# A change to a kernel

A Trainium2 kernel in raw Bass. Each change is traced through the code before it is run; then its result is given, and at the end why.

## The inputs

From the reference program:

~~~python
kernel_name = 'mk_adaln_d1_jaxref_r2_370ba4'
~~~

The reference program's inputs, by name, type and shape:

~~~text
L0_attn_x: float32 [8, 2048, 512]
L0_attn_time_decay: float32 [512]
L0_attn_time_first: float32 [512]
L0_attn_Wk: float32 [512, 512]
L0_attn_Wv: float32 [512, 512]
L0_attn_Wr: float32 [512, 512]
L0_attn_Wo: float32 [512, 512]
L0_attn_ln_gamma: float32 [512]
L0_attn_ln_beta: float32 [512]
L0_ffn_router_w0: float32 [512, 32]
L0_ffn_wg0: float32 [32, 512, 256]
L0_ffn_wu0: float32 [32, 512, 256]
L0_ffn_wd0: float32 [32, 256, 512]
L0_ffn_router_w1: float32 [512, 32]
L0_ffn_wg1: float32 [32, 512, 256]
L0_ffn_wu1: float32 [32, 512, 256]
L0_ffn_wd1: float32 [32, 256, 512]
L0_c: float32 [8, 512]
L0_wmod: float32 [512, 3072]
~~~

## The kernel

This version passes the check below. Parts that the changes do not touch are left out, as marked.

~~~python
from contextlib import ExitStack
import concourse.bass as bass
import concourse.mybir as mybir
P = 128
F32 = mybir.dt.float32
F32R = mybir.dt.float32r
BF16 = mybir.dt.bfloat16
U32 = mybir.dt.uint32
ALU = mybir.AluOpType
ACT = mybir.ActivationFunctionType
AX_X = mybir.AxisListType.X
EPS = 1e-5
# ... lines 13 to 16 left out
CA1, SA, CB1, SB, GA, GBH = range(6)
# ... lines 18 to 28 left out
    for sem, value in waits:
# ... lines 30 to 66 left out
def build(nc, x, vec, wkvr, wo, rw, wex, cT, wmod, out):
    B, T, C = x.shape
# ... lines 69 to 77 left out
    TILES = 2 * N // P + E
    SLOTS = G * TILES
    COLS = -(-SLOTS // P)
    assert SPB == 4 and KC == 4 and C == BANK and TILES % 8 == 0 and N % P == 0 and E == B * 4
    assert GROUPS * SPB % NBANK == 0 and SPLITS == 6 * 6 and WROW == 6 * 512
    xf = x.rearrange("b t c -> (b t) c")
    mod_d = nc.dram_tensor("mod_d", (B, 6 * C), F32, kind="Internal").ap()
    h2g_d = nc.dram_tensor("h2g_d", (N + 2 * P, 2 * C), F32, kind="Internal").ap()
    list_d = nc.dram_tensor("list_d", ((ROWS + 1) * P, 2), F32, kind="Internal").ap()
    wsp_d = nc.dram_tensor("wsp_d", (GE * P, 2 * WROW), F32, kind="Internal").ap()
    with ExitStack() as whole:
        ident = whole.enter_context(nc.sbuf_tensor("ident", [P, P], F32))
        ps = whole.enter_context(nc.psum_tensor("ps", [P, NBANK, BANK], F32))
        base = whole.enter_context(nc.sbuf_tensor("base", [P, GE], F32))
        first_entry = whole.enter_context(nc.sbuf_tensor("first_entry", [P, GE], F32))
        slot = whole.enter_context(nc.sbuf_tensor("slot", [P, COLS], U32))
        sidx = whole.enter_context(nc.sbuf_tensor("sidx", [P, 2, TJ * G * 2], U32))
        pairs = whole.enter_context(nc.sbuf_tensor("pairs", [P, 2, TJ * G * 2, 2], F32))
        with nc.cleanup_on_exit():
            stage_a(nc, locals())
        stage_c(nc, locals())
def stage_a(nc, L):
    B, KC, GE, E, G, C = L["B"], L["KC"], L["GE"], L["E"], L["G"], L["C"]
    N, wex, out = L["N"], L["wex"], L["out"]
    ps, ident, base, first_entry = L["ps"], L["ident"], L["base"], L["first_entry"]
    sidx, pairs = L["sidx"], L["pairs"]
    xf, mod_d, h2g_d, list_d, wsp_d = L["xf"], L["mod_d"], L["h2g_d"], L["list_d"], L["wsp_d"]
    ROWS = L["ROWS"]
    R = TJ * G
    with ExitStack() as ctx:
        def sb(name, shape, dt=F32):
            return ctx.enter_context(nc.sbuf_tensor(name, shape, dt))
        def sem(name):
            return nc.alloc_semaphore(name)
        xin = sb("xin", [P, 4, TJ, C])
        hb = sb("hb", [P, TJ, C])
        h2T = sb("h2T", [P, KC, TT])
        xTh = sb("xTh", [P, KC, TT], F32R)
        xTl = sb("xTl", [P, KC, TT], F32R)
        wTh = sb("wTh", [P, 3, KC, C], F32R)
        wTl = sb("wTl", [P, 3, KC, C], F32R)
        woh = sb("woh", [P, KC, C], F32R)
        wol = sb("wol", [P, KC, C], F32R)
        pw = sb("pw", [P, KC, TT])
        gs = sb("gs", [P, KC, 4])
        cs = sb("cs", [P, 2, TT + 1])
        cr = sb("cr", [P, KC])
        sg = sb("sg", [P, 2, TT])
        aa = sb("aa", [P, 2, TT])
        sTh = sb("sTh", [P, KC, TT], F32R)
        sTl = sb("sTl", [P, KC, TT], F32R)
        h2 = sb("h2", [P, TJ, C])
        sraw = sb("sraw", [P, 4, C])
        shigh = sb("shigh", [P, 4, C], F32R)
        rws = sb("rws", [P, KC, GE])
        lgt = sb("lgt", [P, R, E])
        m8 = sb("m8", [P, R, 8])
        i8 = sb("i8", [P, R, 8], U32)
        ixf = sb("ixf", [P, R, 2])
        nm = sb("nm", [P, R])
        d2 = sb("d2", [P, R])
        e2 = sb("e2", [P, R])
        den = sb("den", [P, R])
        hit = sb("hit", [P, 2, R, E])
        hits = sb("hits", [P, TJ, GE], BF16)
        qq = sb("qq", [P, TJ, GE])
        slf = sb("slf", [P, 2, R])
        mod = sb("mod", [P, 5, C])
        iota = sb("iota", [P, E])
        ones = sb("ones", [P, 1])
        tri = sb("tri", [P, P], BF16)
        oneb = sb("oneb", [P, P], BF16)
        bias = sb("bias", [P, 3, KC])
        tdc = sb("tdc", [P, KC])
        tfc = sb("tfc", [P, KC])
        gmc = sb("gmc", [P, KC])
        btc = sb("btc", [P, KC])
        half = sb("half", [P, TJ])
        stf, mvf, vaf, rsf = sb("stf", [P, TJ, 6]), sb("mvf", [P, TJ, 3]), sb("vaf", [P, TJ]), sb("rsf", [P, TJ])
        nmg = sb("nmg", [P, TJ])
# ... lines 158 to 168 stand in the diff
        proj_done = sem("proj_done")
        backT_done = sem("backT_done")
        logit_done = sem("logit_done")
        frontT_done = sem("frontT_done")
        out_done = sem("out_done")
        rank_done = sem("rank_done")
        k_biased = sem("k_biased")
        r_sig = sem("r_sig")
        s_hi = sem("s_hi")
        h2T_copied = sem("h2T_copied")
        lg_copied = sem("lg_copied")
        x_hi = sem("x_hi")
        stg_hi = sem("stg_hi")
        exped = sem("exped")
        z_ready = sem("z_ready")
        s_ready, s_split = sem("s_ready"), sem("s_split")
        f_rstd, g_rstd, b_rstd = sem("f_rstd"), sem("g_rstd"), sem("b_rstd")
        f_stats, f_aggr, f_var = sem("f_stats"), sem("f_aggr"), sem("f_var")
        h_half, h_ready = sem("h_half"), sem("h_ready")
        g_stats, g_aggr, g_var = sem("g_stats"), sem("g_aggr"), sem("g_var")
        g_nm = sem("g_nm")
        x_split = sem("x_split")
        kv_ready, carry, wk_ready, scan = sem("kv_ready"), sem("carry"), sem("wk_ready"), sem("scan")
        carried = sem("carried")
        wkv_ready = sem("wkv_ready")
        x1_ready = sem("x1_ready")
        b_stats, b_aggr, b_var = sem("b_stats"), sem("b_aggr"), sem("b_var")
        h2_half, h2_ready = sem("h2_half"), sem("h2_ready")
        top_max, top_idx = sem("top_max"), sem("top_idx")
        top_kept, idx_f, hit_ready, hits_ready = sem("top_kept"), sem("idx_f"), sem("hit_ready"), sem("hits_ready")
        rank_read, base_moved, at_hit, at_sum = sem("rank_read"), sem("base_moved"), sem("at_hit"), sem("at_sum")
        slot_ready, id_ready, w_ready = sem("slot_ready"), sem("id_ready"), sem("w_ready")
        wo_scaled = sem("wo_scaled")
        low_pool, low_dve = sem("low_pool"), sem("low_dve")
        def low_of(j):
            return low_dve if j % PER_STEP in DVE_LOW else low_pool
        def bank(s, q):
            return ps[:, (s * GROUPS + q) % NBANK, :]
        def worked(n, q):
            if n < 0:
                return n == -1 and FRONTT <= q < FRONTT + KC
            behind = 2 if q == RANK else 1 if OUTP <= q < RANK or BACKT <= q < BACKT + KC or q == LOGIT else 0
            return n - behind >= 0 and n - behind < 4 * B
        def bank_free(pe, b, s, q):
            at = s * GROUPS + q - NBANK
            while isinstance(b, int) and at > -GROUPS and not worked(4 * b + at // GROUPS, at % GROUPS):
                at -= NBANK
            s0, q0 = at // GROUPS, at % GROUPS
            if q0 == LOGIT:
                who, m, v, s0 = lg_copied, 1, 1, s0 - 1
            elif BACKT <= q0 < BACKT + KC:
                who, m, v, s0 = h2T_copied, 4, q0 - BACKT + 1, s0 - 1
            elif q0 >= FRONTT:
                who, m, v, s0 = x_split, 4, q0 - FRONTT + 1, s0 + 1
            elif q0 == RANK:
                who, m, v, s0 = base_moved, 1, 1, s0 - 2
            elif OUTP <= q0 < RANK:
                who, m, v, s0 = x1_ready, 4, q0 - OUTP + 1, s0 - 1
            else:
                dc = next(i for i in range(KC) if q0 in PROJ[i])
                who, m, v = (scan, wkv_ready, r_sig)[PROJ[dc].index(q0)], 4, dc + 1
            wait(pe, who, cnt(b, s0, m, v))
        block = ctx.enter_context(nc.Block())
        @block.sync
        def _(sp):
            def load_x(b, s):
                row = (b * (4 * TT) + s * TT) if s < 4 else ((b + 1) % B) * (4 * TT) + (s - 4) * TT
                gate(sp, (x1_out, cnt(b, s - 4, 16, 16)), (h2_half, cnt(b, s - 4, 4, 4)))
                sp.dma_start(xin[:, s % 4], xf[bass.ds(row, TT), :].rearrange("(j p) c -> p j c", p=P)
                             ).then_inc(x_in[s % 4], 16)
            def store_x1(b, s):
                wait(sp, x1_ready, cnt(b, s, 4, 4))
                row = b * (4 * TT) + s * TT
                sp.dma_start(out[bass.ds(row, TT), :].rearrange("(j p) c -> p j c", p=P), xin[:, s % 4]
                             ).then_inc(x1_out, 16)
            def store_h2(b, s):
                gate(sp, (h2_ready, cnt(b, s, 4, 4)))
                row = b * (4 * TT) + s * TT
                sp.dma_start(h2g_d[bass.ds(row, TT), 0:C].rearrange("(j p) c -> p j c", p=P), h2[:]
                             ).then_inc(h2_out, 16)
            def spread_gate(b, part):
                sp.dma_start(h2g_d[bass.ds(b * (4 * TT) + part * P, P), C:2 * C],
                             mod_d[bass.ds(b, 1), GBH * C:(GBH + 1) * C].to_broadcast([P, C])
                             ).then_inc(gb_out, 16)
            def load_mod(b, first, n, sem_):
                sp.dma_start(mod[:, first:first + n, :].rearrange("p r c -> p (r c)"),
                             mod_d[bass.ds(b, 1), first * C:(first + n) * C].to_broadcast([P, n * C])
                             ).then_inc(sem_, 16)
            def split_at(b, j):
                e, part = split_no(j) // 6, split_no(j) % 6
                if e < 4:
                    return wex[0], bass.ds(b * (4 * P) + e * P, P), bass.ds(b * (4 * P) + e * P, P), part
                return wex[1], bass.ds(b * (2 * P) + (e - 4) * P, P), bass.ds(b * (2 * P) + (E + e - 4) * P, P), part
            def stage_out(b, j):
                wait(sp, low_of(j), lows(b, j))
                if j not in WO_PART:
                    _, _, rows, part = split_at(b, j)
                    for col, tile in zip(PARTS[part], (shigh[:, j % 4].bitcast(F32), sraw[:, j % 4])):
                        sp.dma_start(wsp_d[rows, col:col + C], tile).then_inc(stg_out[j % 4], 16)
            def stage_in(b, j):
                at = b
                if j >= JOBS:
                    b, j, at = b + 1, j - JOBS, (b + 1) % B
                gate(sp, (low_of(j - 4), lows(b, j - 4)), (stg_out[j % 4], jout(b, j - 4)))
                if j in WO_PART:
                    k = WO_PART[j]
                    sp.dma_start(sraw[:, j % 4], L["wo"][k * P:(k + 1) * P, :]).then_inc(stg_in[j % 4], 16)
                else:
                    src, rows, _, part = split_at(at, j)
                    sp.dma_start(sraw[:, j % 4], src[rows, part * C:(part + 1) * C]).then_inc(stg_in[j % 4], 16)
            def step(b, s, first):
                def turn(i):
                    j = s * PER_STEP + i
                    if i % 2 == 0 and i < 8:
                        spread_gate(b, s * 4 + i // 2)
                    if not (first and j == 0):
                        stage_out(b - 1 if j == 0 else b, (j - 1) % JOBS)
                    stage_in(b, j + 2)
                turn(0)
                load_x(b, s + 2)
                turn(1)
                turn(2)
                if s == 2:
                    gate(sp, (wo_scaled, 4 * b + 4), (h_ready, cnt(b, 3, 4, 4)))
                    load_mod((b + 1) % B, CA1, 2, modf_in)
                    load_mod((b + 1) % B, GA, 1, ga_in)
                turn(3)
                turn(4)
                if not (first and s == 0):
                    store_x1(b, s - 1)
                    store_h2(b, s - 1)
                if s == 0 and not first:
                    wait(sp, h2_ready, cnt(b, -1, 4, 4))
                    load_mod(b, CB1, 2, modb_in)
                for i in range(5, PER_STEP):
# ... lines 304 to 311 stand in the diff
                step(0, s, True)
            with sp.Fori(1, B) as b:
                for s in range(4):
                    step(b, s, False)
            store_x1(B, -1)
            store_h2(B, -1)
            stage_out(B - 1, JOBS - 1)
            sp.wait_ge(x1_out, 16 * 4 * B)
            sp.wait_ge(h2_out, 16 * 4 * B)
            sp.wait_ge(gb_out, 16 * 16 * B)
            for i in range(4):
                sp.wait_ge(stg_out[i], 32 * SPLITS // 4 * B)
            for par in range(2):
                sp.wait_ge(x_in[par], 16 * (B + 1))
                sp.wait_ge(x_in[2 + par], 16 * B)
            sp.wait_ge(modf_in, 16 * (B + 1))
            sp.wait_ge(ga_in, 16 * (B + 1))
            for i in range(4):
                sp.wait_ge(stg_in[i], 16 * (JOBS // 4 * B + (i < 2)))
        @block.tensor
        def _(pe):
            def split3(o, lh, ll, rh, rl, first, last):
                nc.tensor.matmul(o, lh, rh, start=first, stop=False)
                nc.tensor.matmul(o, lh, rl, start=False, stop=False)
                return nc.tensor.matmul(o, ll, rh, start=False, stop=last)
            def project(b, s, dc, parts=(0, 1, 2)):
                d = slice(dc * P, (dc + 1) * P)
                for w in parts:
                    q = PROJ[dc][w]
                    bank_free(pe, b, s, q)
                    for k in range(KC):
                        if dc == 0 and w == 0:
                            pe.wait_ge(x_split, cnt(b, s, 4, k + 1))
                        last = split3(bank(s, q), wTh[:, w, k, d], wTl[:, w, k, d],
                                      xTh[:, k, :], xTl[:, k, :], k == 0, k == KC - 1)
                    last.then_inc(proj_done, 1)
            def back(b, s):
                pe.wait_ge(h2_ready, cnt(b, s - 1, 4, 4))
                for k in range(KC):
                    bank_free(pe, b, s, BACKT + k)
                    for j in range(TJ):
                        last = nc.tensor.transpose(bank(s, BACKT + k)[:, j * P:(j + 1) * P],
                                                   h2[:, j, k * P:(k + 1) * P], ident[:])
                    last.then_inc(backT_done, 1)
            def logits(b, s):
                bank_free(pe, b, s, LOGIT)
                pe.wait_ge(h2T_copied, cnt(b, s - 1, 4, 4))
                for j in range(TJ):
                    for k in range(KC):
                        last = nc.tensor.matmul(bank(s, LOGIT)[:, j * GE:(j + 1) * GE],
                                                h2T[:, k, j * P:(j + 1) * P], rws[:, k, :],
                                                start=(k == 0), stop=(k == KC - 1))
                last.then_inc(logit_done, 1)
            def front(b, s):
                pe.wait_ge(z_ready, cnt(b, s + 1, 4, 4))
                for k in range(KC):
                    bank_free(pe, b, s, FRONTT + k)
                    for j in range(TJ):
                        last = nc.tensor.transpose(bank(s, FRONTT + k)[:, j * P:(j + 1) * P],
                                                   hb[:, j, k * P:(k + 1) * P], ident[:])
                    last.then_inc(frontT_done, 1)
            def output(b, s):
                pe.wait_ge(s_split, cnt(b, s - 1, 4, 4))
                if s == 1:
                    pe.wait_ge(low_of(3), lows(b, 3))
                    pe.wait_ge(low_of(5), lows(b, 5))
                for j in range(TJ):
                    t = slice(j * P, (j + 1) * P)
                    bank_free(pe, b, s, OUTP + j)
                    for k in range(KC):
                        last = split3(bank(s, OUTP + j), sTh[:, k, t], sTl[:, k, t],
                                      woh[:, k, :], wol[:, k, :], k == 0, k == KC - 1)
                    last.then_inc(out_done, 1)
            def ranks(b, s):
                bank_free(pe, b, s, RANK)
                pe.wait_ge(hits_ready, cnt(b, s - 2, 1, 1))
                o = bank(s, RANK)
                for j in range(TJ):
                    for i in range(j):
                        nc.tensor.matmul(o[:, j * GE:(j + 1) * GE], oneb[:], hits[:, i, :], start=(i == 0), stop=False)
# ... lines 392 to 422 left out
        def _(act):
# ... lines 424 to 439 left out
            def stage_hi(b, j):
# ... lines 441 to 445 left out
                else:
                    dst = shigh[:, j % 4]
                nc.scalar.copy(dst, sraw[:, j % 4]).then_inc(stg_hi, 1)
# ... lines 449 to 456 left out
            def turned(b, s):
                for k in range(KC):
                    act.wait_ge(backT_done, cnt(b, s - 1, 4, k + 1))
                    wait(act, logit_done, cnt(b, s - 2, 1, 1))
                    if k == 0 and isinstance(b, int) and b == 0 and s == 1:
                        act.wait_ge(listed, 32)
# ... lines 463 to 478 left out
            def step(b, s, first):
# ... lines 480 to 496 left out
                if back_too:
                    turned(b, s)
# ... lines 499 to 520 left out
            turned(B, 0)
# ... lines 522 to 524 left out
        def _(pool):
# ... lines 526 to 534 left out
            def scale_wo(b, j):
                if WO_PART[j] == 0:
                    pool.wait_ge(ga_in, (b + 1) * 16 if isinstance(b, int) else b * 16 + 16)
                pool.wait_ge(stg_in[j % 4], jin(b, j))
                nc.gpsimd.tensor_tensor(sraw[:, j % 4], sraw[:, j % 4], mod[:, GA, :], ALU.mult).then_inc(wo_scaled, 1)
            def stage_lo(b, j):
# ... lines 541 to 543 left out
                else:
                    dst, high = sraw[:, j % 4].bitcast(F32R), shigh[:, j % 4]
                nc.gpsimd.tensor_tensor(dst, sraw[:, j % 4], high.bitcast(F32), ALU.subtract).then_inc(low_pool, 1)
# ... lines 547 to 554 left out
            def scatter(b, s, first, last):
                if first == 0:
                    if isinstance(b, int) and b == 0 and s == 0:
                        pool.wait_ge(listed, 32)
# ... lines 559 to 611 left out
        def _(dve):
            V = nc.vector
            def norm_front(b, s, part):
                u = s % 4
                if part == 0:
                    dve.wait_ge(x_in[u], 16 * (b + s // 4 + 1) if isinstance(b, int) else b * 16 + (s // 4 + 1) * 16)
# ... lines 618 to 627 left out
                elif part == 1:
                    if s % 4 == 0:
                        row = b + s // 4
                        dve.wait_ge(modf_in, 16 * (row + 1) if isinstance(b, int) else b * 16 + (s // 4 + 1) * 16)
                    wait(dve, frontT_done, cnt(b, s - 1, 4, 4))
                    for j in range(TJ):
                        V.scalar_tensor_tensor(out=hb[:, j, :], in0=xin[:, u, j, :], scalar=mvf[:, j, 0:1],
                                               in1=mod[:, CA1, :], op0=ALU.subtract, op1=ALU.mult).then_inc(h_half, 1)
                elif part == 2:
                    dve.wait_ge(f_rstd, cnt(b, s, 1, 1))
                    for j in range(TJ):
                        dve.wait_ge(h_half, cnt(b, s, 4, j + 1))
                        V.scalar_tensor_tensor(out=hb[:, j, :], in0=hb[:, j, :], scalar=rsf[:, j:j + 1],
                                               in1=mod[:, SA, :], op0=ALU.mult, op1=ALU.add).then_inc(h_ready, 1)
# ... lines 642 to 662 left out
            def chunk(b, s, dc):
# ... lines 664 to 679 left out
                V.tensor_tensor_scan(cs[:, dc % 2, 1:TT + 1], ones[:, 0:1].to_broadcast([P, TT]), wk,
# ... lines 681 to 700 left out
            def modulate(b, s):
                if s == 0:
                    dve.wait_ge(modb_in, (b + 1) * 16 if isinstance(b, int) else b * 16 + 16)
                wait(dve, h2_out, cnt(b, s - 1, 16, 16))
                wait(dve, backT_done, cnt(b, s - 1, 4, 4))
                for j in range(TJ):
                    V.scalar_tensor_tensor(out=h2[:, j, :], in0=xin[:, s % 4, j, :], scalar=mvb[:, j, 0:1],
                                           in1=mod[:, CB1, :], op0=ALU.subtract, op1=ALU.mult).then_inc(h2_half, 1)
                dve.wait_ge(b_rstd, cnt(b, s, 1, 1))
                for j in range(TJ):
                    dve.wait_ge(h2_half, cnt(b, s, 4, j + 1))
                    V.scalar_tensor_tensor(out=h2[:, j, :], in0=h2[:, j, :], scalar=rsb[:, j:j + 1],
                                           in1=mod[:, SB, :], op0=ALU.mult, op1=ALU.add).then_inc(h2_ready, 1)
            def stage_lo(b, j):
                dve.wait_ge(stg_hi, jn(b, j, 1, 1))
                if j in WO_PART:
                    dst, high = wol[:, WO_PART[j], :], woh[:, WO_PART[j], :]
                else:
                    dst, high = sraw[:, j % 4].bitcast(F32R), shigh[:, j % 4]
                V.tensor_tensor(dst, sraw[:, j % 4], high.bitcast(F32), ALU.subtract).then_inc(low_dve, 1)
            def topk(b, s):
                for r in range(R):
                    if r == 0:
                        gate(dve, (lg_copied, cnt(b, s, 1, 1)),
                             (top_idx, cnt(b, s - 1, 8, 8)), (top_kept, cnt(b, s - 1, 2, 2)))
                    V.max(m8[:, r, :], lgt[:, r, :]).then_inc(top_max, 1)
                for r in range(R):
                    gate(dve, (top_max, cnt(b, s, 8, r + 1)), (idx_f, cnt(b, s - 1, 1, 1)))
                    V.max_index(i8[:, r, :], m8[:, r, :], lgt[:, r, :]).then_inc(top_idx, 1)
                wait(dve, exped, cnt(b, s - 1, 9, 9))
                V.tensor_scalar(nm[:], m8[:, :, 0], -1.0, None, ALU.mult).then_inc(top_kept, 1)
                V.tensor_tensor(d2[:], m8[:, :, 1], m8[:, :, 0], ALU.subtract).then_inc(top_kept, 1)
                dve.wait_ge(top_idx, cnt(b, s, 8, 8))
                wait(dve, hit_ready, cnt(b, s - 1, 1, 1))
                V.tensor_copy(ixf[:], i8[:, :, 0:2]).then_inc(idx_f, 1)
                dve.wait_ge(idx_f, cnt(b, s, 1, 1))
                wait(dve, at_sum, cnt(b, s - 1, 1, 1))
                if isinstance(b, int) and b == 0 and s == 0:
                    dve.wait_ge(zeroed, 96)
                V.tensor_tensor(hit[:], iota[:].unsqueeze(1).unsqueeze(1).to_broadcast([P, 2, R, E]),
                                ixf[:].rearrange("p r k -> p k r").unsqueeze(3).to_broadcast([P, 2, R, E]),
                                ALU.is_equal).then_inc(hit_ready, 1)
                dve.wait_ge(hit_ready, cnt(b, s, 1, 1))
                wait(dve, rank_done, cnt(b, s - 1, 1, 1))
                V.tensor_tensor(hits[:].rearrange("p j e -> p (j e)"), hit[:, 0].rearrange("p r e -> p (r e)"),
                                hit[:, 1].rearrange("p r e -> p (r e)"), ALU.add).then_inc(hits_ready, 1)
            def place(b, s):
                u = s % 2
                o = bank(s + 2, RANK)
                dve.wait_ge(rank_done, cnt(b, s, 1, 1))
                wait(dve, base_moved, cnt(b, s - 1, 1, 1))
                wait(dve, at_hit, cnt(b, s - 1, 1, 1))
                V.tensor_tensor(qq[:], o[:, 0:TJ * GE].rearrange("p (j e) -> p j e", j=TJ),
                                base[:].unsqueeze(1).to_broadcast([P, TJ, GE]), ALU.add).then_inc(rank_read, 1)
                dve.wait_ge(rank_read, cnt(b, s, 1, 1))
                V.tensor_tensor(base[:], o[:, TJ * GE:(TJ + 1) * GE], base[:], ALU.add).then_inc(base_moved, 1)
                dve.wait_ge(base_moved, cnt(b, s, 1, 1))
                V.tensor_tensor(hit[:].rearrange("p k r e -> p k (r e)"), hit[:].rearrange("p k r e -> p k (r e)"),
                                qq[:].rearrange("p j e -> p (j e)").unsqueeze(1).to_broadcast([P, 2, R * E]),
                                ALU.mult).then_inc(at_hit, 1)
                dve.wait_ge(at_hit, cnt(b, s, 1, 1))
                wait(dve, slot_ready, cnt(b, s - 1, 1, 1))
                V.tensor_reduce(slf[:], hit[:], AX_X, ALU.add).then_inc(at_sum, 1)
                dve.wait_ge(exped, cnt(b, s, 9, 9))
                wait(dve, scattered[u], dcnt(b, s - 2, 16))
                wv = pairs[:, u, :, 1].rearrange("p (r k) -> p r k", k=2)
                V.reciprocal(wv[:, :, 0], den[:]).then_inc(w_ready, 1)
                dve.wait_ge(w_ready, cnt(b, s, 2, 1))
                V.tensor_tensor(wv[:, :, 1], e2[:], wv[:, :, 0], ALU.mult).then_inc(w_ready, 1)
                V.tensor_scalar(pairs[:, u, :, 0], pairs[:, u, :, 0], 2.0 * TT, None, ALU.add).then_inc(id_ready, 1)
                dve.wait_ge(at_sum, cnt(b, s, 1, 1))
                V.tensor_copy(sidx[:, u, :].rearrange("p (r k) -> p k r", k=2), slf[:]).then_inc(slot_ready, 1)
            def step(b, s, first):
                norm_front(b, s + 1, 1)
                if not (first and s < 2):
                    topk(b, s - 2)
                chunk(b, s, 0)
                norm_front(b, s + 1, 2)
                if not (first and s == 0):
                    residual(b, s - 1)
                norm_front(b, s + 1, 3)
                if not (first and s < 2):
                    place(b, s - 2)
                if not (first and s == 0):
                    modulate(b, s - 1)
                stage_lo(b, s * PER_STEP + 4)
                chunk(b, s, 1)
                stage_lo(b, s * PER_STEP + 5)
                chunk(b, s, 2)
                stage_lo(b, s * PER_STEP + 6)
                norm_front(b, s + 2, 0)
                chunk(b, s, 3)
                split_x(b, s)
            for part in range(4):
# ... lines 795 to 800 stand in the diff
                for s in range(4):
                    step(b, s, False)
            topk(B, -2)
            place(B, -2)
            residual(B, -1)
            modulate(B, -1)
            topk(B, -1)
            place(B, -1)
def setup(nc, L, A):
    B, KC, C, E, GE = L["B"], L["KC"], L["C"], L["E"], L["GE"]
# ... lines 811 to 820 stand in the diff
    wm = [hb[:], sraw[:], shigh[:].bitcast(F32)]
    cin = aa[:, 0, 0:KC * B].rearrange("p (k b) -> p k b", k=KC)
    csig = aa[:, 1, 0:KC * B].rearrange("p (k b) -> p k b", k=KC)
    csil = sg[:, 0, 0:KC * B].rearrange("p (k b) -> p k b", k=KC)
    tdn = sg[:, 0, KC * B:KC * B + KC]
    mrow = [mod[0:B, i, :] for i in range(5)] + [cs[0:B, 0, 0:C]]
    ORDER = (SA, CA1, GA, SB, CB1, GBH)
    with ExitStack() as ctx:
        def sem(name):
            return nc.alloc_semaphore(name)
        small_in, rw_in = sem("s_small_in"), sem("s_rw_in")
        raw_in = [sem(f"s_raw_in{i}") for i in range(3)]
        wm_in = [sem(f"s_wm_in{i}") for i in range(3)]
# ... lines 834 to 840 stand in the diff
            sp.dma_start(aa[:, 0, 0:KC * B], L["cT"]).then_inc(small_in, 16)
            for i, t in enumerate((tdc, tfc, gmc, btc)):
                sp.dma_start(t[:], L["vec"][i]).then_inc(small_in, 16)
            def load_wm(i):
                if i >= 3:
                    sp.wait_ge(modded, i - 2)
                sp.dma_start(wm[i % 3], L["wmod"][:, i * C:(i + 1) * C].rearrange("(k p) d -> p k d", p=P)
                             ).then_inc(wm_in[i % 3], 16)
            load_wm(0)
            load_wm(1)
            for w in range(3):
                sp.dma_start(raw[w], L["wkvr"][w].rearrange("(k p) d -> p k d", p=P)).then_inc(raw_in[w], 16)
            for s in range(2):
                sp.dma_start(xin[:, s], xf[s * TT:(s + 1) * TT, :].rearrange("(j p) c -> p j c", p=P)).then_inc(x_in[s], 16)
            for i in range(2, 6):
                load_wm(i)
# ... lines 857 to 863 stand in the diff
            g = nc.gpsimd
            g.memset(ident[:], 0.0).then_inc(filled, 1)
            g.memset(tri[:], 1.0).then_inc(filled, 1)
            g.memset(oneb[:], 1.0)
            g.memset(ones[:], 1.0)
            g.memset(half[:], -0.5)
            for t in (A["mvf"], A["mvg"], A["mvb"]):
                g.memset(t[:, :, 2:3], EPS)
            g.memset(hit[:], 0.0).then_inc(made, 1)
            pattern = h2T[:].rearrange("p k t -> p (k t)").rearrange("p (a n c) -> p a n c", a=8, c=2)
            g.memset(pattern[:, :, :, 1], 0.0)
            pool.wait_ge(made, 1)
            g.iota(pattern[:, :, :, 0], [[0, 8], [1, P]], base=L["N"], channel_multiplier=0,
                   allow_small_or_imprecise_dtypes=True).then_inc(made, 1)
            ids = pairs[:].rearrange("p u (j k) c -> p u j k c", j=TJ)[:, :, :, :, 0]
            for u in range(2):
                g.iota(ids[:, u], [[P, TJ], [0, 4]], base=(u - 2) * TT, channel_multiplier=1,
                       allow_small_or_imprecise_dtypes=True)
            for t in (L["base"], L["first_entry"]):
                g.iota(t[:], [[L["N"], GE]], base=0, channel_multiplier=0, allow_small_or_imprecise_dtypes=True)
            g.iota(L["slot"][:], [[P, L["COLS"]]], base=0, channel_multiplier=1)
            g.iota(iota[:], [[1, E]], base=0, channel_multiplier=0, allow_small_or_imprecise_dtypes=True)
            pool.wait_ge(filled, 2)
            g.affine_select(out=ident[:], in_=ident[:], compare_op=ALU.not_equal, fill=1.0, base=0,
                            pattern=[[-1, P]], channel_multiplier=1)
            g.affine_select(out=tri[:], in_=tri[:], compare_op=ALU.is_gt, fill=0.0, base=0,
                            pattern=[[1, P]], channel_multiplier=-1)
        @block.scalar
        def _(act):
            act.wait_ge(small_in, 80)
            nc.scalar.activation(tdc[:], tdc[:], ACT.Sigmoid).then_inc(sig, 1)
            nc.scalar.activation(tfc[:], tfc[:], ACT.Sigmoid).then_inc(sig, 1)
            nc.scalar.activation(csig, cin, ACT.Sigmoid).then_inc(sig, 1)
            for w in range(3):
                act.wait_ge(raw_in[w], 16)
                for k in range(KC):
                    nc.scalar.activation(wTh[:, w, k, :], raw[w][:, k, :], ACT.Copy, scale=gmc[:, k:k + 1]).then_inc(hi, 1)
            act.wait_ge(made, 2)
            zero = hit[:].rearrange("p k r e -> p (k r e)")
            for at in (N, N + P):
                for half_ in range(2):
                    act.dma_start(h2g_d[at:at + P, half_ * C:(half_ + 1) * C], zero).then_inc(zeroed, 16)
                act.dma_start(out[at:at + P, :], zero).then_inc(zeroed, 16)
            pattern = h2T[:].rearrange("p k t -> p (k t)")
            act.dma_start(list_d[ROWS * P:(ROWS + 1) * P, :].rearrange("n c -> (n c)").unsqueeze(0),
                          pattern[0:1, 0:2 * P]).then_inc(listed, 16)
            rows = list_d[0:ROWS * P, :].rearrange("(p a n) c -> p a (n c)", p=P, n=8 * P)
            act.dma_start(rows, pattern.unsqueeze(1).to_broadcast([P, ROWS // (8 * P), 8 * P * 2])).then_inc(listed, 16)
        @block.tensor
        def _(pe):
            def row(i):
                pe.wait_ge(wm_in[i % 3], 16 * (i // 3 + 1))
                for k in range(KC):
                    last = nc.tensor.matmul(ps[0:B, i, :], csil[:, k, :], wm[i % 3][:, k, :],
                                            start=(k == 0), stop=(k == KC - 1))
                last.then_inc(modded, 1)
            pe.wait_ge(silu, 1)
            row(0)
            row(1)
            pe.wait_ge(small_in, 80)
            for w in range(3):
                pe.wait_ge(raw_in[w], 16)
                if w == 2:
                    pe.wait_ge(row_kept, 1)
                for k in range(KC):
                    last = nc.tensor.matmul(ps[0:1, 6 + w % 2, :], btc[:, k:k + 1], raw[w][:, k, :],
                                            start=(k == 0), stop=(k == KC - 1))
                last.then_inc(biased, 1)
                row(2 + w)
            for w in range(3):
                if w == 0:
                    pe.wait_ge(made, 1)
                    pe.wait_ge(row_kept, 3)
                for dc in range(KC):
                    at = w * KC + dc
                    last = nc.tensor.matmul(ps[:, 6, at:at + 1], brow[w][:, dc * P:(dc + 1) * P],
                                            ones[0:1, :], start=True, stop=True)
            last.then_inc(turned, 1)
            row(5)
        @block.vector
        def _(dve):
# ... lines 945 to 956 left out
            while m < TT:
                V.tensor_tensor(pw[:, :, m:2 * m], pw[:, :, 0:m], tdn.unsqueeze(2).to_broadcast([P, KC, m]),
# ... lines 959 to 965 left out
            def keep_row(i):
# ... lines 967 to 969 left out
                if r in (SA, SB):
                    V.tensor_copy(mrow[i], p).then_inc(row_done, 1)
                elif r in (CA1, CB1):
                    V.tensor_scalar(mrow[i], p, 1.0, None, ALU.add).then_inc(row_done, 1)
                else:
# ... lines 975 to 979 left out
                    V.scalar_tensor_tensor(out=mrow[i], in0=sign, scalar=-1.0, in1=size, op0=ALU.add,
# ... lines 981 to 989 left out
            for w in range(3):
# ... lines 991 to 993 left out
                V.tensor_copy(brow[w], ps[0:1, 6 + w % 2, :]).then_inc(row_kept, 1)
            dve.wait_ge(turned, 1)
            V.tensor_copy(bias[:].rearrange("p w k -> p (w k)"), ps[:, 6, 0:3 * KC])
            keep_row(5)
def stage_c(nc, L):
    KC, C, H, N, E, GE, G, B = L["KC"], L["C"], L["H"], L["N"], L["E"], L["GE"], L["G"], L["B"]
    ROWS, TILES, SLOTS, COLS = L["ROWS"], L["TILES"], L["SLOTS"], L["COLS"]
    ps, ident, base, first_entry = L["ps"], L["ident"], L["base"], L["first_entry"]
    slot, sidx, pairs = L["slot"], L["sidx"], L["pairs"]
    h2g_d, list_d, wsp_d, wex, out = L["h2g_d"], L["list_d"], L["wsp_d"], L["wex"][1], L["out"]
# ... lines 1004 to 1006 left out
    RING = 8
# ... lines 1008 to 1011 left out
    with ExitStack() as ctx:
        def sb(name, shape, dt=F32):
            return ctx.enter_context(nc.sbuf_tensor(f"c_{name}", shape, dt))
        def sem(name):
            return ctx.enter_context(nc.semaphore(f"c_{name}"))
# ... lines 1017 to 1041 left out
        before = sb("before", [1, COLS * P])
# ... lines 1043 to 1056 left out
        numbered, chain, listed, l_in = sem("numbered"), sem("chain"), sem("listed"), sem("l_in")
# ... lines 1058 to 1060 left out
        x_in = [sem(f"x_in{r}") for r in range(RING)]
# ... lines 1062 to 1109 left out
        def _(pool):
            def gather(n):
                nc.gpsimd.indirect_dma_start(
                    out=xg[:, n % RING, :], out_offset=None, in_=h2g_d,
                    in_offset=bass.IndirectOffsetOnAxis(ap=idx[:, n:n + 1], axis=0)).then_inc(x_in[n % RING], 16)
# ... lines 1115 to 1119 left out
            pool.wait_ge(listed, 1)
# ... lines 1121 to 1149 left out
        def _(pe):
# ... lines 1151 to 1154 left out
            def turn_x(it, s):
                r = s % RING
                pe.wait_ge(x_in[r], rnd(it, s, RING))
# ... lines 1158 to 1197 left out
            pe.wait_ge(listed, 1)
# ... lines 1199 to 1281 left out
        def _(dve):
# ... lines 1283 to 1294 left out
            def find_lists():
# ... lines 1296 to 1304 left out
                for g in range(G):
                    last = V.tensor_tensor_scan(cum[:, g * E:(g + 1) * E], ones[:, 0:1].to_broadcast([P, E]),
# ... lines 1307 to 1317 left out
                cumb = cum[:].unsqueeze(1).to_broadcast([P, COLS, GE])
                link(V.tensor_tensor(past[:], cumb, place[:].unsqueeze(2).to_broadcast([P, COLS, GE]), ALU.is_le))
# ... lines 1320 to 1331 left out
                V.tensor_copy(rowu[:], row[:]).then_inc(listed, 1)
# ... lines 1333 to 1410 left out
def kernel(**inputs):
# ... lines 1412 to 1416 left out
    E, C, H = a["L0_ffn_wg0"].shape
# ... lines 1418 to 1444 left out
~~~

## The check

Each version is built for the chip and then run in the instruction-level simulator with its race detector on. The run must end, and the outputs must be finite and agree with the reference within bounds. A version can fail by a data race, a semaphore race, a deadlock, NaN or inf, wrong values, a read of memory that it has not written, or a refusal by the build. The simulator fills memory that was never written with NaN and refuses most reads of bytes that still belong to an earlier tile. The race detector takes semaphore waits and drains, with what follows from them, as order. Queue order serves between TensorE's matmuls and transposes, except in the row-tile case below; on another engine it does not order a compute instruction's write after an earlier compute instruction's read, whatever the distance. It also counts as data races, when nothing orders them, two engines on one PSUM bank and 32-partition quadrant, reads included; two matmuls from different row tiles of one tiling mode into one bank and quadrant; and two Pool instructions in which different Q7 cores both read or both write the same 16 partitions, the cores being counted from each operand's start partition. A wait on an engine's compute instruction covers its earlier compute instructions. Most reads of SBUF or PSUM bytes last written under another tensor's name are refused, padding included.

## Change 1, to the kernel above

~~~diff
--- before.py
+++ after.py
@@ -158,11 +158,11 @@
         stg, mvg, vag, rsg = sb("stg", [P, TJ, 6]), sb("mvg", [P, TJ, 3]), sb("vag", [P, TJ]), sb("rsg", [P, TJ])
         stb, mvb, vab, rsb = sb("stb", [P, TJ, 6]), sb("mvb", [P, TJ, 3]), sb("vab", [P, TJ]), sb("rsb", [P, TJ])
         x_in = [sem(f"x_in{i}") for i in range(4)]
-        mod_out = sem("mod_out")
+        mod_out, modf_in = sem("mod_out"), sem("modf_in")
         listed, zeroed = sem("listed"), sem("zeroed")
         setup(nc, L, locals())
         x1_out, h2_out, gb_out = sem("x1_out"), sem("h2_out"), sem("gb_out")
-        modf_in, modb_in, ga_in = sem("modf_in"), sem("modb_in"), sem("ga_in")
+        modb_in, ga_in = sem("modb_in"), sem("ga_in")
         stg_in = [sem(f"stg_in{i}") for i in range(4)]
         stg_out = [sem(f"stg_out{i}") for i in range(4)]
         scattered = [sem("scattered0"), sem("scattered1")]
@@ -304,8 +304,7 @@
                     turn(i)
             stage_in(0, 0)
             stage_in(0, 1)
-            sp.wait_ge(mod_out, 96)
-            load_mod(0, CA1, 2, modf_in)
+            sp.wait_ge(mod_out, 64)
             load_mod(0, CB1, 2, modb_in)
             load_mod(0, GA, 1, ga_in)
             for s in range(4):
@@ -795,6 +794,7 @@
                 norm_front(0, 0, part)
             split_x(0, -1)
             norm_front(0, 1, 0)
+            dve.wait_ge(mod_out, 64)
             for s in range(4):
                 step(0, s, True)
             with dve.Fori(1, B) as b:
@@ -811,10 +811,10 @@
     ps, ident = L["ps"], L["ident"]
     names = ("xin", "hb", "wTh", "wTl", "pw", "gs", "cs", "h2", "rws", "iota", "ones", "tri",
              "oneb", "bias", "tdc", "tfc", "gmc", "btc", "half", "hit", "h2T", "pairs", "mod", "aa", "sg",
-             "sraw", "shigh", "mod_out", "x_in", "listed", "zeroed")
+             "sraw", "shigh", "mod_out", "modf_in", "x_in", "listed", "zeroed")
     (xin, hb, wTh, wTl, pw, gs, cs, h2, rws, iota, ones, tri,
      oneb, bias, tdc, tfc, gmc, btc, half, hit, h2T, pairs, mod, aa, sg,
-     sraw, shigh, mod_out, x_in, listed, zeroed) = (A[n] for n in names)
+     sraw, shigh, mod_out, modf_in, x_in, listed, zeroed) = (A[n] for n in names)
     N, ROWS, xf, out, h2g_d, list_d = (L[n] for n in ("N", "ROWS", "xf", "out", "h2g_d", "list_d"))
     raw = [xin[:, 2], xin[:, 3], h2[:]]
     brow = [aa[0:1, 1, 0:C], sg[0:1, 1, 0:C], cs[0:1, 1, 0:C]]
@@ -834,7 +834,7 @@
         filled, sel = sem("s_filled"), sem("s_sel")
         sig, biased, hi, lo, bias_kept = sem("s_sig"), sem("s_biased"), sem("s_hi_w"), sem("s_lo_w"), sem("s_bias_kept")
         silu, modded, row_done, chain = sem("s_silu"), sem("s_modded"), sem("s_row_done"), sem("s_chain")
-        made, row_kept, turned = sem("s_made"), sem("s_row_kept"), sem("s_turned")
+        ab_out, made, row_kept, turned = sem("s_ab_out"), sem("s_made"), sem("s_row_kept"), sem("s_turned")
         block = ctx.enter_context(nc.Block())
         @block.sync
         def _(sp):
@@ -857,7 +857,11 @@
             sp.dma_start(rws[:], L["rw"].rearrange("(k p) e -> p k e", p=P)).then_inc(rw_in, 16)
             for i, r in enumerate(ORDER):
                 sp.wait_ge(row_done, i + 1)
-                sp.dma_start(L["mod_d"][:, r * C:(r + 1) * C], mrow[i]).then_inc(mod_out, 16)
+                sp.dma_start(L["mod_d"][:, r * C:(r + 1) * C], mrow[i]).then_inc(ab_out if i < 2 else mod_out, 16)
+                if i == 3:
+                    sp.wait_ge(ab_out, 32)
+                    sp.dma_start(mod[:, CA1:CA1 + 2, :].rearrange("p r c -> p (r c)"),
+                                 L["mod_d"][0:1, CA1 * C:(CA1 + 2) * C].to_broadcast([P, 2 * C])).then_inc(modf_in, 16)
             sp.wait_ge(rw_in, 16)
         @block.gpsimd
         def _(pool):
~~~

### Trace

1. The diff, hunk by hunk.
- Semaphores: `modf_in` is now allocated before `setup(nc, L, locals())` and leaves the later line.
- Sync queue, stage_a start: `wait_ge(mod_out, 96)` becomes 64, and `load_mod(0, CA1, 2, modf_in)` goes.
- Vector queue: `dve.wait_ge(mod_out, 64)` is added before the first `step(0, s, True)`.
- Setup names: `modf_in` is added to both the string tuple and the unpacked tuple.
- Setup semaphores: `ab_out` is added.
- Setup store loop: stores 0 and 1 increment `ab_out`, stores 2 to 5 increment `mod_out`. After store 3 the queue waits `ab_out` at 32 and a DMA fills `mod[:, 0:2, :]` from `mod_d[0:1, 0:2C]`, with `modf_in` +16.

2. Names and counts. `modf_in` exists when `locals()` is taken, and both tuples place it between `mod_out` and `x_in`. The line `ab_out, made, row_kept, turned` has four names and four `sem` calls. `ab_out` gets 2 x 16 = 32. `mod_out` gets i = 2, 3, 4, 5, so 4 x 16 = 64. Both waits ask for the full total, which the Trainium skill (DMA: Bandwidth & Descriptors) requires before data counts as landed. Here every increment that can reach either semaphore must arrive, so no partial mix satisfies a wait.

3. Is the new load's source complete? `CA1, SA, CB1, SB, GA, GBH = range(6)` and `ORDER = (SA, CA1, GA, SB, CB1, GBH)`. Store 0 writes mod_d columns C to 2C (SA) and store 1 writes 0 to C (CA1). The load reads row 0, columns 0 to 2C, exactly those two stores' columns. `sp.wait_ge(ab_out, 32)` stands between them on the issuing queue, so the DRAM read follows both writes. The values are those the removed `load_mod(0, CA1, 2, modf_in)` would fetch: `first * C` = 0, n = 2.

4. Does the load overwrite staging that is still wanted? `mrow[i] = mod[0:B, i, :]` for i below 5. The staging index is the order index, not the row's meaning: slot 0 of `mod` stages SA and slot 1 stages CA1. The load writes all partitions of slots 0 and 1. The accesses there are the Vector writes of `keep_row(0)` and `keep_row(1)`, ordered by `row_done`, and the reads by stores 0 and 1, ordered by `ab_out` 32. Slots 2, 3 and 4 (GA, SB, CB1 staging) are outside 0:2. Had the range reached slot 2, store 2 would have been exposed; it does not. The scratch of `keep_row` for GA and GBH is in lines left out, so whether `sign` or `size` lies in `mod` cannot be read. Its visible outputs use `mrow[i]` only, and all five `mod` slots are staging there.

5. Can the mid-loop wait hang? Stores 0 and 1 are already issued on this queue at i = 3 and need nothing later. Row 4's store is only delayed. The setup `load_wm` calls all precede the loop, so the PE and Vector rows 4 and 5 do not depend on this point. It closes without a cycle.

6. Loads at the start of stage_a. `load_mod(0, CB1, 2, modb_in)` writes slots 2 and 3 and reads columns 2C to 4C (CB1 and SB); `load_mod(0, GA, 1, ga_in)` writes slot 4 and reads column block 4. Overwritten staging is read by stores 2, 3 and 4; source columns come from stores 4, 3 and 2. All three, and GBH's store 5, are covered by `mod_out` 64. `spread_gate` reads GBH columns in mod_d on the same queue, after that wait. Later `load_mod((b + 1) % B, CA1, 2, ...)` reads rows stored under `ab_out`, which this queue has waited for.

7. `modf_in` values. The first use, `norm_front(0, 0, 1)`, waits 16 x (0 + 1) = 16, met by the setup load. At s = 2 of b = 0 the second load brings 32, behind a gate on `h_ready` for s = 3; `h_ready` comes from Vector after it passed the 16. In the loop, b = 1, s = 2 brings 48, and b = B-1 brings 16(B+1). Vector's wait at `norm_front(b, 4, 1)` is 16b + 32, so b = 1 wants 48. The final wait is `16 * (B + 1)`. No extra or missing increment.

8. What did the old `modf_in` wait imply for Vector? It implied `mod_out` 96, so that every staging row had been read. Now the load behind it waits only for stores 0 and 1. The question is which staging buffer Vector could overwrite while later stores are in flight. `mrow[5]` is `cs[0:B, 0, 0:C]`, read by store 5. `chunk` writes `cs[:, dc % 2, 1:TT + 1]`, and with dc = 0 that is the same slab. This would be a write after a DMA read. The first `chunk` call lies inside `step(0, 0, True)`, and `dve.wait_ge(mod_out, 64)` precedes the loop, covering store 5. The hazard closes for Vector.

9. Vector work ahead of that wait: `norm_front(0, 0, 0..3)`, `split_x(0, -1)`, `norm_front(0, 1, 0)`. The printed parts write `hb` and read `xin`, `mod[:, CA1]` and `mod[:, SA]`. `hb` was wm[0], last read by PE row(3), and Vector has passed `keep_row(5)`, which follows it. The left-out parts have declared buffers stf, mvf, rsf, xTl for such work; nothing printed puts them in `cs` or `mod[:, 2:5]`.

10. Other engines that once inherited order through Vector. Pool reads `mod[:, GA, :]` after `ga_in`, unaffected. ACT might write column 0 of `cs` for the carry, but the carry lines (664 to 679) are left out and cannot settle which engine writes it. The scan itself is Vector's. ACT's writes into `sg` and `aa` touch nothing that stores 2 to 5 read.

11. PE. The banks used in setup are read by Vector in `keep_row`, the `brow` copies and the bias copy. `front` waits `z_ready`, whose ACT instruction waits for Vector's `g_nm`; that follows all of those, and a wait on an engine's compute instruction covers its earlier ones. `rws` arrives under `rw_in`, waited by the sync queue after the new DMA, so `modf_in` no longer carries that wait. The first `logits` follows `h2_ready`, which follows `modb_in` at `modulate(0, 0)`, whose load is issued after the `rw_in` wait. That path closes it. `zeroed` and `listed` keep their own explicit waits.

12. Operand legality and space. The new DMA has a DRAM row broadcast to [P, 2C] and a contiguous fp32 SBUF destination, the same form as `load_mod`; no cast is involved, so an SP-issued DMA may do it. No SBUF is added, and only one semaphore more.

13. Weighing. The riskiest new access is Vector's early run past `modf_in` toward `cs`, still being read by store 5; `dve.wait_ge(mod_out, 64)` closes it. The overwrite of `mod` slots 0 and 1 is closed by `ab_out` 32. What remains is only unseen carry and scratch lines. The forecast is a pass.

Verdict before the run: it passes the check (chance of passing: 88 in 100).

### Result

The version passed the check. It also gave the right result on a Trainium2 chip.

## Why change 1 passed

A near version failed with a data race:

~~~text
RaceCondition: Single-core race (core 0)
WRITE(cs) without proper synchronization with prior op READ(cs) that updates mod_out to 64, but this WRITE only waited on mod_out >= 0. The prior op is SDMA packets on HWDGE queue of SP (qSPDynamicHW) engines 0,1,2,3,4,5,6,7 (#23 on engine 0).
Prior Instruction I-85 :  SP DMACopy wait:S[s_row_done]>=6 out=[dt.float32@mod_d_set+2560:[[3072, 8], [1, 512]]] in=[dt.float32@cs_set:[[1026, 8], [1, 512]]] queue=qSPDynamicHW mode=Copy oob_is_err=True cce_op=AluOpType.bypass single_packet=False ant_dge_precooked=True  update:S[mod_out]+=16
[cut]
~~~

From that version to this one:

~~~diff
--- before.py
+++ after.py
@@ -795,4 +795,5 @@
             split_x(0, -1)
             norm_front(0, 1, 0)
+            dve.wait_ge(mod_out, 64)
             for s in range(4):
                 step(0, s, True)
~~~

The easiest break is `cs`. Setup stages its last modulation row in `cs[0:B, 0, 0:C]`, and the last store copies that row to `mod_d`. `chunk` with dc = 0 later writes `cs[:, dc % 2, 1:TT + 1]`, the same slab.

In the passing kernel the sync queue waited `mod_out` at 96, all six stores, before it issued the first `modf_in` load. Vector's `modf_in` wait therefore also covered the store's read of `cs`. The change issues that load after store i = 3, behind only `ab_out` at 32, so `modf_in` no longer says anything about store i = 5. The sync queue's own wait at 64 holds back its later loads, not Vector.

The added `dve.wait_ge(mod_out, 64)` stands before the first `step`. Four stores add 16 each, so 64 means all of them have landed.

The near version differs only by lacking this line. Its message names I-85, `wait:S[s_row_done]>=6`, reading `cs_set` and bringing `mod_out` to 64, against a `cs` write that waited for `mod_out >= 0`. The writer is not named; likely it is a write in `chunk`. The deciding rule is in the message, and the Trainium skill (DMA: Bandwidth & Descriptors) agrees that the full completion count is what shows a DMA's data has landed.

The trace in hindsight. The forecast was right. Step 8 decided it: it found that the `modf_in` wait had implied all six stores, named `mrow[5]` in `cs` as the exposed buffer, and closed it with `dve.wait_ge(mod_out, 64)` before the first `chunk`. No printed line makes a step false.

Steps 4, 9, 10 and 11 rested partly on left-out lines: the scratch of `keep_row`, parts of `norm_front` and `split_x`, the carry in `chunk`, and the instruction that increments `z_ready`. The passing run settles for the simulator that none of them raced on the schedule built, including Vector's work ahead of the new wait. The correct result on the chip is separate evidence of right values there, not proof that every order is enforced.

To carry over. When a load is moved ahead of a wait for a whole group of stores, list every buffer those stores read, and check that each engine that reuses one still waits for its store, directly or through another semaphore.
